# A change to a kernel

A Trainium2 kernel in Tile. Each change is traced through the code before it is run; then its result is given, and at the end why.

## The inputs

The reference program's inputs, by name, type and shape:

~~~text
x: float32 [10000, 512]
src: int32 [160000]
dst: int32 [160000]
edge_weight: float32 [160000]
L0_gnn_W: float32 [512, 512]
L0_gnn_bias: float32 [512]
L0_mix_w_qkv: float32 [1536, 512]
L0_mix_w_out: float32 [512, 512]
L0_mix_gamma: float32 [512]
L0_ffn_router_w: float32 [11, 512]
L0_ffn_W1: float32 [6, 512, 341]
L0_ffn_b1: float32 [6, 341]
L0_ffn_W2: float32 [6, 341, 512]
L0_ffn_b2: float32 [6, 512]
~~~

## The kernel

This version passes the check below. Parts that the changes do not touch are left out, as marked.

~~~python
from contextlib import ExitStack
from functools import partial
import concourse.bass as bass
import concourse.tile as tile
from concourse import mybir
from concourse._compat import with_exitstack
from concourse.masks import make_identity
F32 = mybir.dt.float32
I32 = mybir.dt.int32
AF = mybir.ActivationFunctionType
ALU = mybir.AluOpType
AX = mybir.AxisListType
PSUM = bass.MemoryType.PSUM
DRAM = bass.MemoryType.DRAM
P = 128
SQ = 32
SUB = 4
EPS = 1e-5
HEAD = 64
QSCALE = HEAD ** -0.5
PAIRED = 448
GROUP = 4
# ... lines 23 to 32 stand in the diff
LAG = 16
LEAD = 8
AHEAD = 16
NORM2 = 7.0
PARTITIONS_OF_6 = [
    (6,), (5, 1), (4, 2), (4, 1, 1), (3, 3), (3, 2, 1), (3, 1, 1, 1),
    (2, 2, 2), (2, 2, 1, 1), (2, 1, 1, 1, 1), (1, 1, 1, 1, 1, 1),
]
@with_exitstack
def gps_layer_kernel(
    ctx: ExitStack,
    tc: tile.TileContext,
    x: bass.AP,
    src: bass.AP,
    dst: bass.AP,
    edge_w: bass.AP,
    gnn_w: bass.AP,
    gnn_bias: bass.AP,
    w_qkv_t: bass.AP,
    w_out_t: bass.AP,
# ... lines 53 to 60 left out
):
    nc = tc.nc
    N, D = x.shape
    NET = src.shape[1]
    KB = D // P
    NP = router_t.shape[1]
    NE = b2.shape[0]
    HID = w1.shape[1]
# ... lines 69 to 71 left out
    NBASE = -(-((NE - 2) * F) // P)
    chunks = []
    base = 0
    while base < N:
        rows = min(P, (N - base) // SUB)
        chunks.append((base, rows))
        base += rows * SUB
    assert base == N
    NCH = len(chunks)
    def tokens(t, c):
        b, r = chunks[c]
        return t[b : b + r * SUB, :].rearrange("(p s) d -> p s d", s=SUB)
    const = ctx.enter_context(tc.tile_pool(name="const", bufs=1))
    small = ctx.enter_context(tc.tile_pool(name="small", bufs=4))
# ... lines 86 to 105 left out
    node = const.tile([P, NCH, SUB], F32, name="node")
    nc.gpsimd.iota(node, pattern=[[P * SUB, NCH], [1, SUB]], base=0, channel_multiplier=SUB,
# ... lines 108 to 111 left out
    bias_b = const.tile([P, D], F32, name="bias_b")
    nc.scalar.dma_start(bias_b, gnn_bias.to_broadcast([P, D]))
    gamma_b = const.tile([P, D], F32, name="gamma_b")
    nc.scalar.dma_start(gamma_b, gamma.to_broadcast([P, D]))
    row_of = const.tile([P, NCH, SUB], I32, name="row_of")
    stats2 = const.tile([P, NCH, SUB, 2], F32, name="stats2")
    xn_d = dram.tile([N, D], F32, name="xn_d")
    qT_d = [dram.tile([P, KB, SUB * r], F32, name=f"qT_d{c}") for c, (_, r) in enumerate(chunks)]
    z_d = [dram.tile([r, SUB, D], F32, name=f"z_d{c}") for c, (_, r) in enumerate(chunks)]
    x1_d = [dram.tile([r, SUB, D], F32, name=f"x1_d{c}") for c, (_, r) in enumerate(chunks)]
# ... lines 122 to 126 left out
    assert all(n <= NCH and w in CARRIES for n, w in AT_HAND) and CARRIES[-1] < NW
    part_d = dram.tile([ZERO_ROW + P, D], F32, name="part_d")
    by_window = part_d.rearrange("(w q) d -> w q d", q=WIN)
    def behind(inst, other):
        tc.add_manual_dep(inst.ins, other.ins.name, mybir.DependencyInfo(
            mybir.DependencyClass.NoSync, mybir.DependencyReason.SCHED_ONLY), reason="order of work")
    def row_stats(t, r, mv, on_pool=False):
        st = small.tile([P, SUB, nc.vector.BN_STATS_DIM], F32, name="st")
        for s in range(SUB):
            nc.vector.bn_stats(st[:r, s, :], t[:r, s, :])
            nc.vector.bn_aggr(mv[:r, s, :], st[:r, s, :])
        ve = small.tile([P, SUB], F32, name="ve")
# ... lines 139 to 142 left out
        root = small.tile([P, SUB], F32, name="root")
        nc.scalar.activation(root[:r], ve[:r], AF.Sqrt)
        nc.vector.reciprocal(root[:r], root[:r])
        near = small.tile([P, SUB], F32, name="near")
        nc.vector.tensor_tensor(near[:r], root[:r], root[:r], ALU.mult)
        nc.vector.scalar_tensor_tensor(near[:r], near[:r], -0.5, ve[:r], op0=ALU.mult, op1=ALU.mult)
        nc.vector.scalar_tensor_tensor(mv[:r, :, 1], near[:r], 1.5, root[:r], op0=ALU.add, op1=ALU.mult)
    def normalize(o, t, r, mv, pool=0):
        for s in range(SUB):
            (nc.vector if s < SUB - pool else nc.gpsimd).tensor_scalar(
                o[:r, s, :], t[:r, s, :], mv[:r, s, 0:1], mv[:r, s, 1:2],
                op0=ALU.subtract, op1=ALU.mult)
    def softmax_rows(q, r, s):
        q3 = q[:r, s, :].rearrange("p (h e) -> p h e", e=HEAD)
        qs = small.tile([P, D // HEAD], F32, name="qs")
        nc.vector.tensor_reduce(qs[:r], q3, axis=AX.X, op=ALU.add)
        nc.vector.reciprocal(qs[:r], qs[:r])
        nc.vector.tensor_tensor(q3, q3, qs[:r, :, None].to_broadcast([r, D // HEAD, HEAD]), ALU.mult)
    def transposed(o, t, r, psum, tag, by_act=(1, 3)):
        for kb in range(KB):
            pt = psum.tile([P, SUB * P], F32, name="pt", tag=tag)
            for s in range(SUB):
                nc.tensor.transpose(pt[:, s * r : (s + 1) * r], t[:r, s, kb * P : (kb + 1) * P],
                                    ident[:r, :r])
            (nc.scalar.copy if kb in by_act else nc.vector.tensor_copy)(
                o[:, kb, : SUB * r], pt[:, : SUB * r])
    def times(po, t, s, r, w):
        for kb in range(KB):
            nc.tensor.matmul(po[:r, :], t[:, kb, s * r : (s + 1) * r], w[:, kb, :],
                             start=kb == 0, stop=kb == KB - 1)
    psum = ctx.enter_context(tc.tile_pool(name="ps", bufs=6, space=PSUM))
# ... lines 174 to 189 left out
    def product(o, lhs, rhs, start=True, stop=True):
        n = len(lhs)
        for j in range(n):
            nc.tensor.matmul(o, lhs[j], rhs[j], start=start and j == 0, stop=stop and j == n - 1,
                             skip_group_check=True)
    def seven(keys, queries, s, r, t, t_sum, w, w_sum, between):
# ... lines 196 to 204 left out
        def times_of(lhs, rhs):
            p = psum.tile([P, D], F32, name="p7", tag="ps")[:r]
# ... lines 207 to 211 left out
        first = psum.tile([P, D], F32, name="p7", tag="ps")[:r]
        product(first, a(0, 0), b(0, 0), stop=False)
        u = small.tile([P, D], F32, name="u7", bufs=1)[:r]
        nc.scalar.copy(u, first)
# ... lines 216 to 227 left out
    io_f = {}
    held_w = {}
    def experts_weights():
        wp = held_w["pool"] = ctx.enter_context(tc.tile_pool(name="f_w", bufs=1, reuse_waits="tile"))
        w1_sb = held_w["w1"] = wp.tile([P, KB, NBASE * P], F32, name="w1_sb")
        w2_sb = held_w["w2"] = wp.tile([P, NBASE, D], F32, name="w2_sb")
        held_w["w1_sum"] = wp.tile([P, 4, KH, PAIRS * P], F32, name="w1_sum")
        b1_sb = held_w["b1"] = wp.tile([P, NF], F32, name="b1_sb")
        b2_sb = held_w["b2"] = wp.tile([NE, D], F32, name="b2_sb")
        held_w["b2_rows"] = wp.tile([P, D], F32, name="b2_b")
        rw_sb = held_w["router"] = wp.tile([P, KB, NP], F32, name="rw_sb")
        nc.scalar.dma_start(rw_sb, router_t.rearrange("(k p) d -> p k d", p=P))
        nc.scalar.dma_start(b1_sb[:, : NF - 1], b1_a)
        nc.scalar.dma_start(b1_sb[: fsz[-1], NF - 1 :], b1_b)
        nc.scalar.dma_start(b2_sb, b2)
        for j in range(KB):
            for g in range(P // SQ):
                nc.gpsimd.dma_start(w1_sb[g * SQ : (g + 1) * SQ, j, :], features(w1)[j, g, :, : NBASE * P])
        nc.gpsimd.dma_start(w2_sb, w2[: NBASE * P, :].rearrange("(f p) d -> p f d", p=P))
    def features(t):
        return t.rearrange("(g j e) h -> j g e h", g=P // SQ, j=KB)
    def rows_in(c):
        r = chunks[c][1]
        xn = io_f["in"].tile([P, SUB, D], F32, name="xn2")
        if r % SQ:
            for j in range(KB):
                for g in range(P // SQ):
                    nc.sync.dma_start(xn[:r, :, j * P + g * SQ : j * P + (g + 1) * SQ],
                                      x1_d[c][:, :, g * P + j * SQ : g * P + (j + 1) * SQ])
        else:
            squares = x1_d[c].rearrange("(b t) s (g e) -> g t s b e", t=SQ, g=P // SQ)
            by = xn[:, :, : r // SQ * P].rearrange("p s (b e) -> p s b e", e=P)
# ... lines 260 to 284 stand in the diff
        if r % SQ:
            for j in range(KB):
                pt = psum.tile([P, SUB * P], F32, name="pt", tag="ps")
                for s in range(SUB):
                    nc.tensor.transpose(pt[:, s * r : (s + 1) * r], xn[:r, s, j * P : (j + 1) * P],
                                        ident[:r, :r])
                (nc.scalar.copy if j % 2 else nc.vector.tensor_copy)(xnT[:, j, : SUB * r], pt[:, : SUB * r])
        else:
            nc.vector.transpose(
                xnT[:, :, : SUB * r].rearrange("p j (m t) -> p m j t", t=SQ),
                xn[:, :, : r // SQ * P].rearrange("p s (b j e) -> p (s b) j e", j=KB, e=SQ))
        return xnT
    def turned_in(c, xnT):
        h = 2 * chunks[c][1]
        xs = io_f["in"].tile([P, 4, KH, HALF], F32, name="xs")
        sums_for([xs[:, i, :, :h] for i in range(4)], xnT[:, :KH, :h], xnT[:, :KH, h : 2 * h],
                 xnT[:, KH:, :h], xnT[:, KH:, h : 2 * h])
        return xnT, xs
    def sums_of_weights():
        w1_sb, w1_sum = held_w["w1"], held_w["w1_sum"]
# ... lines 305 to 309 left out
    with ExitStack() as ph:
        mixing = mean_ctx.enter_context(tc.tile_pool(name="b_w", bufs=1, side="right"))
        wq = mixing.tile([P, KB, D], F32, name="wq")
        xsum = mixing.tile([P, D], F32, name="xsum")
        context = query_ctx.enter_context(tc.tile_pool(name="b_g", bufs=1, side="right"))
        G = context.tile([P, KB, D], F32, name="G")
        mix = G
        ep = edge_ctx.enter_context(tc.tile_pool(name="edge", bufs=1))
        ew = edge_ctx.enter_context(tc.tile_pool(name="edge_w", bufs=3))
# ... lines 319 to 321 left out
        xp = keys_ctx.enter_context(tc.tile_pool(name="b_xn", bufs=KEPT, side="right"))
# ... lines 323 to 326 left out
        a_io = norm_ctx.enter_context(tc.tile_pool(name="a_io", bufs=4))
        normal = []
        def normal_rows(n):
            for c in range(len(normal), min(len(normal) + n, NCH)):
                r = chunks[c][1]
                xt = (xp if c < KEPT else a_io).tile([P, SUB, D], F32, name="xn")
                nc.sync.dma_start(xt[:r], tokens(x, c))
                mv = small.tile([P, SUB, 2], F32, name="mv")
                row_stats(xt, r, mv, on_pool=True)
                minus = small.tile([P, SUB], F32, name="minus")
                nc.vector.tensor_scalar(minus[:r], mv[:r, :, 0], -1.0, None, op0=ALU.mult)
                for i in range(SUB):
                    if i % 2:
                        nc.gpsimd.tensor_scalar(xt[:r, i, :], xt[:r, i, :], mv[:r, i, 0:1], mv[:r, i, 1:2],
                                                op0=ALU.subtract, op1=ALU.mult)
                    else:
                        nc.scalar.activation(xt[:r, i, :], xt[:r, i, :], AF.Identity, bias=minus[:r, i : i + 1])
                        nc.scalar.activation(xt[:r, i, :], xt[:r, i, :], AF.Copy, scale=mv[:r, i, 1:2])
                nc.scalar.dma_start(tokens(xn_d, c), xt[:r])
                normal.append(xt)
# ... lines 347 to 364 left out
        def place_edges():
# ... lines 366 to 384 left out
                nc.vector.tensor_tensor(o[:, 2 * PAIRED :], t[:, 2 * PAIRED :], per_window[:, PAIRED:NW], op)
            by_window_of(place, bases, place, ALU.subtract)
            by_window_of(place, gap, on_w, ALU.is_equal)
            nc.vector.tensor_tensor(on_w, on_w, w_sb, ALU.mult)
            nc.vector.memset(jump[:, 0:1], 1.0)
            nc.vector.tensor_scalar(jump[:, 1:], gap[:, : NW - 1], -1.0, float(WIN), op0=ALU.mult, op1=ALU.add)
            good = tmp.tile([P, NET], F32, name="good", tag="whole")
            by_window_of(place, gap, good, ALU.is_le)
            nc.vector.scalar_tensor_tensor(good, place, 0.0, good, op0=ALU.is_ge, op1=ALU.mult)
            nc.vector.scalar_tensor_tensor(good, place, float(WIN - 1), good, op0=ALU.is_lt, op1=ALU.mult,
                                           accum_out=count[:, 0:1])
            nc.vector.tensor_scalar(good[:, :NW], gap, 0.0, None, op0=ALU.is_ge)
            nc.vector.scalar_tensor_tensor(good[:, : NW - 1], gap[:, : NW - 1], float(WIN), good[:, : NW - 1],
                                           op0=ALU.is_lt, op1=ALU.mult, accum_out=count[:, 1:2])
            for i, (n, w) in enumerate(AT_HAND):
                nc.vector.tensor_scalar(count[:, 2 + i : 3 + i], bases[:, w : w + 1],
                                        float(chunks[n][0] if n < NCH else N), None, op0=ALU.is_ge)
        ALL_GOOD = P * (NET + NW - 1 + len(AT_HAND))
        def find_rows(c, other):
# ... lines 404 to 412 stand in the diff
        def tiles_of(i):
            w = i * GROUP
            return (2 * w, 2) if w < PAIRED else (w + PAIRED, 1)
        def groups_of(n):
            return max(0, min(NQ, n // (2 * GROUP) if n < 2 * PAIRED else (n - PAIRED) // GROUP))
        def past(i, n):
            j = i + 1
            while tiles_of(j + 1)[0] < tiles_of(i + 1)[0] + n:
                j += 1
            return j
        def edges_in(i):
            t0, batch = tiles_of(i)
            n = min(GROUP * batch, NET - t0)
            m = [None] * n
            for j in range(batch):
                for h in range(GROUP):
                    k = h * batch + j
                    if k < n:
                        m[k] = pools["m"].tile([P, D], F32, name="msg")
# ... lines 432 to 440 left out
            nc.vector.tensor_tensor(
                sel[:, :n, 1:], sel[:, :n, 1:],
                w_sb[:, t0 : t0 + n, None].to_broadcast([P, n, WIN - 1]), ALU.mult)
            nc.vector.tensor_copy(sel[:, :n, 0:1], on_w[:, t0 : t0 + n, None])
            return batch, m, sel
        def edges_summed(i, batch, m, sel):
            pm = psum_e.tile([P, D], F32, name="pm")
            for j in range(batch):
                for h in range(GROUP):
                    k = h * batch + j
                    nc.tensor.matmul(pm[h * WIN : (h + 1) * WIN, :], sel[:, k, :], m[k] if k < len(m) else m[0],
                                     start=j == 0, stop=j == batch - 1, skip_group_check=True)
            part = ew.tile([P, D], F32, name="part")
            nc.scalar.copy(part, pm)
# ... lines 455 to 458 left out
        held = {"edges": []}
        def norms(i, w):
            sq = b_io.tile([P, KB, D], F32, name="sq", tag="qT")
# ... lines 462 to 466 left out
        def as_they_are():
            nc.vector.tensor_scalar(n_big, n_big, NORM2, None, op0=ALU.is_le)
            nc.vector.tensor_tensor(n_big[:, 0:1], n_big[:, 0:1], n_big[:, 1:2], ALU.mult)
# ... lines 470 to 472 left out
        def oddities():
            n_good = ew.tile([P, 1], F32, name="n_good", bufs=1)
            nc.vector.tensor_reduce(n_good, count, axis=AX.X, op=ALU.add)
            pn = psum.tile([1, 1], F32, name="pn", tag="ps")
            nc.tensor.matmul(pn, n_good, ones, start=True, stop=True)
            n = ew.tile([1, 2], F32, name="n", bufs=1)
            nc.vector.tensor_scalar(n[:, 0:1], pn, -1.0, float(ALL_GOOD), op0=ALU.mult, op1=ALU.add)
            nc.vector.tensor_scalar(n[:, 1:2], n_big[:, 0:1], -1.0, 1.0, op0=ALU.mult, op1=ALU.add)
            nc.vector.tensor_tensor(n_odd, n[:, 0:1], n[:, 1:2], ALU.add)
        def next_nodes():
            pn = psum.tile([P, NJ], F32, name="pnext", tag="ps")
            for b, (w, r) in enumerate(carries):
                nc.tensor.transpose(pn[:r, b : b + 1], bases[0:1, w + 1 : w + 1 + r], ident[0:1, 0:1])
            for b, (w, r) in enumerate(carries):
                nc.vector.tensor_copy(nexts[:r, b : b + 1], pn[:r, b : b + 1])
        def carry_loads(b):
# ... lines 489 to 493 left out
            held["loads"] = on, own
        def carry(b):
            w, r = carries[b]
            on, own = held.pop("loads")
            to = bases[:, w + 1 : w + 1 + r]
            same = ew.tile([P, P], F32, name="same", bufs=1)
            nc.vector.scalar_tensor_tensor(same[:r, :r], to[:r], nexts[:r, b : b + 1], until[:r, :r],
                                           op0=ALU.is_equal, op1=ALU.mult)
            pt = psum.tile([P, D], F32, name="pcarry", tag="ps")
            nc.tensor.matmul(pt[:r], same[:r, :r], on[:r], start=True, stop=not b)
            if b:
                last = carries[b - 1][1]
                same0 = ew.tile([P, P], F32, name="same0", bufs=1)
                nc.vector.scalar_tensor_tensor(same0[:last, :r], to[:last], bases[:last, w : w + 1],
                                               from_last[last][:last].to_broadcast([last, r]), op0=ALU.is_equal, op1=ALU.mult)
                nc.tensor.matmul(pt[:r], same0[:last, :r], held["total"][:last], start=False, stop=True)
            if b < NJ - 1:
                held["total"] = ew.tile([P, D], F32, name="total", bufs=1)
                nc.scalar.copy(held["total"][:r], pt[:r])
            nc.vector.tensor_tensor(own[:r], own[:r], pt[:r], ALU.add)
            nc.scalar.dma_start(by_window[w + 1 : w + 1 + r, 1, :], own[:r])
        done = [0, 0.0]
        EARLY_TOTAL = PRODUCT * KB * EARLY * 3 * KB
        def edges_to(stop):
            while done[0] < stop:
                i = done[0]
                while sum(len(m) for _, m, _ in held["edges"]) <= AHEAD and i + len(held["edges"]) < NQ:
                    held["edges"].append(edges_in(i + len(held["edges"])))
                edges_summed(i, *held["edges"].pop(0))
                done[0] += 1
                for b, (w, r) in enumerate(carries):
# ... lines 525 to 528 left out
        def work(us):
            done[1] += us
            if not pools:
                normal_rows(int(done[1] / EARLY_TOTAL * (NCH + 1)) + 2 - len(normal))
                return
            edges_to(groups_of(int(done[1] / PACE)))
        in_order = ph.enter_context(ExitStack())
        in_order.enter_context(tc.manual_schedule(engines={mybir.EngineType.PE}))
        def general_path():
            with ExitStack() as pb:
                fp = pb.enter_context(tc.tile_pool(name="far", bufs=1))
                kp = pb.enter_context(tc.tile_pool(name="with_max", bufs=1, side="right"))
# ... lines 541 to 544 left out
        def all_edges(fp):
# ... lines 546 to 557 left out
            with tc.For_i(0, NET) as t:
# ... lines 559 to 571 left out
                nc.vector.tensor_scalar(sel, pd, cd, cw, op0=ALU.is_equal, op1=ALU.mult)
                before = fp.tile([P, P], F32, name="before")
                seen = fp.tile([P, 1], F32, name="seen")
                nc.vector.scalar_tensor_tensor(before, pd, cd, earlier, op0=ALU.is_equal,
                                               op1=ALU.mult, accum_out=seen)
                off = fp.tile([P, 1], F32, name="off")
                nc.vector.tensor_scalar(off, cd, spare, None, op0=ALU.subtract)
                nc.vector.scalar_tensor_tensor(off, seen, 0.0, off, op0=ALU.is_equal, op1=ALU.mult)
# ... lines 580 to 588 left out
        def with_maxima(kp):
# ... lines 590 to 593 left out
            for c, (_, r) in enumerate(chunks):
                n = SUB * r
                xn = kp.tile([P, SUB, D], F32, name="xn_m")
                nc.sync.dma_start(xn[:r], tokens(xn_d, c))
                xnT = kp.tile([P, KB, SUB * P], F32, name="xnT_m")
                transposed(xnT, xn, r, psum, "ps")
                for cb in range(KB):
                    pk = psum.tile([P, SUB * P], F32, name="pk", tag="ps")
# ... lines 602 to 609 left out
                    nc.scalar.activation(kt[:, :n], pk[:, :n], AF.Exp, bias=nm, accum_out=rs)
# ... lines 611 to 613 left out
                    nc.vector.scalar_tensor_tensor(ksum[:, cb : cb + 1], ksum[:, cb : cb + 1], fade,
                                                   rs, op0=ALU.mult, op1=ALU.add)
                    pt = psum.tile([P, SUB, P], F32, name="pkt", tag="ps")
# ... lines 617 to 620 left out
                    pc = psum.tile([P, D], F32, name="pc", tag="ps")
                    for s in range(SUB):
                        nc.tensor.matmul(pc, ktok[:r, s, :], xn[:r, s, :], start=s == 0, stop=s == SUB - 1)
                    nc.vector.scalar_tensor_tensor(G[:, cb, :], G[:, cb, :], fade, pc,
                                                   op0=ALU.mult, op1=ALU.add)
                qt = kp.tile([P, SUB, D], F32, name="qt_m")
                for s in range(SUB):
                    pq = psum.tile([P, D], F32, name="pq", tag="ps")
# ... lines 629 to 636 left out
                qT = kp.tile([P, KB, SUB * P], F32, name="qT_m")
                transposed(qT, qt, r, psum, "ps")
                nc.sync.dma_start(qT_d[c], qT[:, :, :n])
# ... lines 640 to 642 left out
        def rows_of(c):
            if c < KEPT:
                return normal[c]
            xn = xp.tile([P, SUB, D], F32, name="xn")
            nc.sync.dma_start(xn[: chunks[c][1]], tokens(xn_d, c))
            return xn
        def turned_rows(c, xn):
            xnT = b_io.tile([P, KB, SUB * P], F32, name="xnT")
            transposed(xnT, xn, chunks[c][1], psum, "ps")
            return xnT
        def finish(o, ek, r, at):
            if o is ek:
                nc.vector.tensor_tensor(kacc[:r], kacc[:r], ek[:r, at, :], ALU.add)
            else:
                softmax_rows(o, r, at)
        xn = rows_of(0)
        xnT = turned_rows(0, xn)
        for c, (_, r) in enumerate(chunks):
            if c == EARLY:
                normal_rows(NCH)
# ... lines 663 to 668 stand in the diff
                                                                 reuse_waits="tile"))
            if c + 1 < NCH:
                xn_next = rows_of(c + 1)
            ek = b_io.tile([P, SUB, D], F32, name="ek")
            qt = b_io.tile([P, SUB, D], F32, name="qt")
            if c < EARLY:
                for o, w in ((ek, wk), (qt, wq)):
                    sums = []
                    for s in range(SUB):
                        po = psum.tile([P, D], F32, name="pk", tag="ps")
                        times(po, xnT, s, r, w)
                        work(KB * PRODUCT)
                        sums.append(po)
                        if c == 0 and o is ek and s < SUB - 1:
                            continue
                        if c == 0 and o is ek:
                            norms(0, wk)
                            norms(1, wq)
                            as_they_are()
                        for i, po in enumerate(sums):
                            at = s + 1 - len(sums) + i
                            nc.scalar.activation(o[:r, at, :], po[:r], AF.Exp, scale=usable[:r])
                            finish(o, ek, r, at)
# ... lines 692 to 700 left out
                    nc.scalar.activation(ek[:r, s, :], first, AF.Exp, scale=usable[:r])
                    nc.scalar.activation(ek[:r, s2, :], ek[:r, s2, :], AF.Exp, scale=usable[:r])
                    finish(ek, ek, r, s)
                    finish(ek, ek, r, s2)
                    for q in (s, s2):
                        nc.scalar.activation(qt[:r, q, :], qt[:r, q, :], AF.Exp, scale=usable[:r])
                        finish(qt, ek, r, q)
            if c + 1 < NCH:
                xnT = turned_rows(c + 1, xn_next)
            for cb in range(KB):
                pc = psum.tile([P, D], F32, name="pc", tag="ps")
                for s in range(SUB):
                    nc.tensor.matmul(pc, ek[:r, s, cb * P : (cb + 1) * P], xn[:r, s, :],
                                     start=s == 0, stop=s == SUB - 1)
                if c:
                    added = nc.vector.tensor_tensor(G[:, cb, :], G[:, cb, :], pc, ALU.add)
                else:
                    nc.vector.tensor_copy(G[:, cb, :], pc)
                work(SUB * PRODUCT)
                if cb == KB // 2 - 1:
# ... lines 721 to 731 stand in the diff
                xn = xn_next
        wvo = kvp.tile([P, 2, KB, D], F32, name="wvo", tag="wv_wo")
        wv, wo = wvo[:, 0], wvo[:, 1]
        nc.sync.dma_start(wv, w_qkv_t[:, 2 * D :].rearrange("(k p) d -> p k d", p=P))
        nc.sync.dma_start(wo, w_out_t.rearrange("(k p) d -> p k d", p=P))
        ps = psum.tile([P, KB], F32, name="pks", tag="ps")
        for cb in range(KB):
            nc.tensor.matmul(ps[:, cb : cb + 1], kacc[:, cb * P : (cb + 1) * P], ones, start=True, stop=True)
        nc.vector.tensor_copy(ksum, ps)
        edges_to(past(CARRIES[FIXED] // GROUP, LAG) + 1)
        keys_ctx.close()
        in_order.close()
        general_path()
        in_order = ph.enter_context(ExitStack())
        in_order.enter_context(tc.manual_schedule(engines={mybir.EngineType.PE}))
        with ExitStack() as pb:
            tmp = pb.enter_context(tc.tile_pool(name="c_tmp", bufs=1, side="right", reuse_waits="tile"))
            rk = small.tile([P, KB], F32, name="rk")
            nc.vector.reciprocal(rk, ksum)
            GT = tmp.tile([P, KB, D], F32, name="GT")
            transposed(GT, G, P, psum, "ps")
            edges_to(done[0] + 1)
            heads = tmp.tile([P, KB, P], F32, name="heads")
            nc.vector.memset(heads, 0.0)
            for cb in range(KB):
                pc = psum.tile([P, P], F32, name="pctx", tag="ps")
                for kb in range(KB):
                    nc.tensor.matmul(pc, GT[:, kb, cb * P : (cb + 1) * P],
                                     wv[:, kb, cb * P : (cb + 1) * P],
                                     start=kb == 0, stop=kb == KB - 1)
                for b in (0, HEAD):
                    blk = slice(b, b + HEAD)
                    nc.vector.tensor_scalar(heads[blk, cb, blk], pc[blk, blk],
                                            rk[blk, cb : cb + 1], QSCALE, op0=ALU.mult, op1=ALU.mult)
                edges_to(done[0] + 1)
                pt = psum.tile([P, P], F32, name="pht", tag="ps")
                nc.tensor.transpose(pt, heads[:, cb, :], ident)
                headsT = tmp.tile([P, P], F32, name="headsT", bufs=2)
                nc.vector.tensor_copy(headsT, pt)
                pm = psum.tile([P, D], F32, name="pmix", tag="ps")
# ... lines 772 to 777 stand in the diff
        io = query_ctx.enter_context(tc.tile_pool(name="c_io", bufs=2, side="right", reuse_waits="tile"))
        def far_enough(c):
            for n, w in AT_HAND:
                if c < n:
                    edges_to(min(NQ, past(w // GROUP, LAG + LEAD) + 1))
                    return w * WIN
            if "m" in pools:
                edges_to(NQ)
                carry_loads(NJ - 1)
                carry(NJ - 1)
                pools.clear()
                edge_ctx.close()
            return ZERO_ROW + P
        def gathered(c):
            r = chunks[c][1]
            n_rows = far_enough(c)
            at = io.tile([P, SUB, D], F32, name="at")
            for s in range(SUB):
                nc.gpsimd.indirect_dma_start(
                    out=at[:r, s, :], out_offset=None, in_=part_d[:n_rows, :],
                    in_offset=bass.IndirectOffsetOnAxis(ap=row_of[:r, c, s : s + 1], axis=0))
            if not pools and not held_w:
                experts_weights()
            return at
        def queries_in(c):
            qT = io.tile([P, KB, SUB * P], F32, name="qT", bufs=1)
            nc.sync.dma_start(qT[:, :, : SUB * chunks[c][1]], qT_d[c])
            return qT
        def rows_again(c):
            xt = io.tile([P, SUB, D], F32, name="xt")
            nc.sync.dma_start(xt[: chunks[c][1]], tokens(x, c))
            return xt
# ... lines 810 to 835 stand in the diff
                nc.vector.scalar_tensor_tensor(ot[:r, s, :], ot[:r, s, :], mv[:r, s, 0:1],
# ... lines 837 to 858 stand in the diff
                io_f["in"] = ctx.enter_context(tc.tile_pool(name="f_in", bufs=1, reuse_waits="tile"))
                io_f["squares"] = io_f["in"].tile([P, P // SQ, P], F32, name="squares")
                for b in range(P // SQ):
                    nc.vector.tensor_copy(
# ... lines 863 to 869 stand in the diff
        query_ctx.close()
    w1_sb, w1_sum = held_w["w1"], held_w["w1_sum"]
    wp, w2_sb, b1_sb, b2_sb, b2_b, rw_sb = (
        held_w[name] for name in ("pool", "w2", "b1", "b2", "b2_rows", "router"))
    last = wg
    psum_r = ctx.enter_context(tc.tile_pool(name="r_ps", bufs=1, space=PSUM, reuse_waits="tile"))
    pmean = psum_r.tile([1, D], F32, name="pmean")
    pw = wp.tile([1, NE, NP], F32, name="pw")
    nc.gpsimd.memset(pw, 0.0)
    for i, parts in enumerate(PARTITIONS_OF_6):
        for j, part in enumerate(parts):
            nc.gpsimd.memset(pw[:, j, i : i + 1], part / 6)
    iota = wp.tile([1, NP], F32, name="iota")
    nc.gpsimd.iota(iota, pattern=[[1, NP]], base=0, channel_multiplier=0,
                   allow_small_or_imprecise_dtypes=True)
    ones_row = wp.tile([1, P], F32, name="ones_row")
    nc.gpsimd.memset(ones_row, 1.0)
    owner = wp.tile([P, NF, NE], F32, name="owner")
    nc.gpsimd.memset(owner, 1.0)
# ... lines 889 to 892 left out
    mean = wp.tile([1, D], F32, name="mean")
    meanT = wp.tile([P, KB], F32, name="meanT")
    lm = wp.tile([1, 8], F32, name="lm")
    probs = wp.tile([1, NP], F32, name="probs")
    top = wp.tile([1, 2], F32, name="top")
    comb = wp.tile([1, NP], F32, name="comb")
    e_row = wp.tile([1, NE], F32, name="e_row")
    more = wp.tile([1, 1], F32, name="more")
    n_more = wp.tile([1, 1], I32, name="n_more")
    e_col = wp.tile([NE, P], F32, name="e_col")
    scale = wp.tile([P, NF], F32, name="scale")
    def mean_row():
        r = chunks[-1][1]
        nc.tensor.matmul(pmean, ones, xsum, start=True, stop=False)
# ... lines 907 to 909 left out
        nc.vector.tensor_scalar(mean, pmean, 1.0 / N, None, op0=ALU.mult)
    def mean_column():
# ... lines 912 to 915 left out
    def weights_of_experts():
# ... lines 917 to 921 left out
        nc.scalar.activation(probs, pl[0:1, :NP], AF.Exp, bias=lm[:, 0:1], accum_out=lm[:, 1:2])
        nc.vector.reciprocal(lm[:, 2:3], lm[:, 1:2])
        nc.vector.tensor_scalar(probs, probs, lm[:, 2:3], None, op0=ALU.mult)
        hot = []
        rest = probs
        for k in range(2):
            nc.vector.tensor_reduce(top[:, k : k + 1], rest, axis=AX.X, op=ALU.max)
            at = wp.tile([1, NP], F32, name=f"top_at{k}")
            nc.vector.tensor_scalar(at, rest, top[:, k : k + 1], -100.0, op0=ALU.is_equal, op1=ALU.mult)
            nc.vector.tensor_tensor(at, at, iota, ALU.add)
            first = wp.tile([1, 1], F32, name=f"first{k}")
            nc.vector.tensor_reduce(first, at, axis=AX.X, op=ALU.min)
            hk = wp.tile([1, NP], F32, name=f"hot{k}")
            nc.vector.tensor_scalar(hk, at, first, None, op0=ALU.is_equal)
            hot.append(hk)
            if k == 0:
                rest = wp.tile([1, NP], F32, name="rest")
                nc.vector.scalar_tensor_tensor(rest, hk, -2.0, probs, op0=ALU.mult, op1=ALU.add)
        nc.vector.tensor_tensor(lm[:, 3:4], top[:, 0:1], top[:, 1:2], ALU.add)
        nc.vector.reciprocal(lm[:, 4:5], lm[:, 3:4])
        nc.vector.tensor_scalar(top, top, lm[:, 4:5], None, op0=ALU.mult)
        nc.vector.tensor_scalar(comb, hot[0], top[:, 0:1], None, op0=ALU.mult)
        nc.vector.scalar_tensor_tensor(comb, hot[1], top[:, 1:2], comb, op0=ALU.mult, op1=ALU.add)
        nc.vector.tensor_tensor(pw, pw, comb[:, None, :].to_broadcast([1, NE, NP]), ALU.mult)
        nc.vector.tensor_reduce(e_row, pw, axis=AX.X, op=ALU.add)
        nc.vector.scalar_tensor_tensor(e_row, e_row, 1e-6, e_row, op0=ALU.is_gt, op1=ALU.mult)
        nc.vector.tensor_reduce(more, e_row[:, NE - 2 :], axis=AX.X, op=ALU.max)
        nc.vector.tensor_scalar(n_more, more, 0.0, None, op0=ALU.is_gt)
    def weigh(f, at):
        m = fsz[f]
        if at % 2:
            nc.scalar.activation(w2_sb[:m, at, :], w2_sb[:m, at, :], AF.Copy, scale=scale[:m, f : f + 1])
        else:
            nc.vector.tensor_scalar(w2_sb[:m, at, :], w2_sb[:m, at, :], scale[:m, f : f + 1], None, op0=ALU.mult)
    def weighed():
# ... lines 957 to 959 left out
        nc.vector.tensor_tensor(owner, owner, pe[:, None, :NE].to_broadcast([P, NF, NE]), ALU.mult)
# ... lines 961 to 967 left out
    def bias_rows():
# ... lines 969 to 975 left out
    def hidden(c, xnT, xs, between):
        r = chunks[c][1]
# ... lines 978 to 989 left out
        for p in range(PAIRS):
            q = p + PAIRS
            px, py, pz = (psum.tile([P, 2, HALF], F32, name=name, tag="ps") for name in ("px", "py", "pz"))
# ... lines 993 to 1000 left out
            nc.scalar.copy(u, px[:, 0])
# ... lines 1002 to 1018 left out
        for f in PLAIN:
            ph1 = psum.tile([P, SUB * P], F32, name="ph1", tag="ps")
# ... lines 1021 to 1024 left out
        for step in between:
            step()
        return pairs, plain
    def rows_out(c, xt, pairs, plain):
        r = chunks[c][1]
# ... lines 1030 to 1035 left out
        for s in range(SUB // 2):
# ... lines 1037 to 1041 left out
            px, py, pz = (psum.tile([P, 2, DH], F32, name=name, tag="ps") for name in ("px", "py", "pz"))
# ... lines 1043 to 1050 left out
            nc.scalar.copy(u, px[:, 0])
            nc.vector.tensor_tensor(u, u, px[:, 1], ALU.add)
            product(px[:, 0], a(1) + a_plain(s), w(1, 0) + w_plain(0), start=False)
            for i in (s, s2):
                nc.vector.tensor_tensor(xt[:r, i, :], xt[:r, i, :], b2_b[:r], ALU.add)
            v = sp.tile([P, 2, DH], F32, name="v")[:r]
            nc.vector.tensor_tensor(v, py, u[:, None, :].to_broadcast([r, 2, DH]), ALU.add)
            product(py[:, 0], a_plain(s2), w_plain(1), start=False)
            nc.vector.tensor_tensor(xt[:r, s2, DH:], xt[:r, s2, DH:], v[:, 1], ALU.add)
            nc.vector.tensor_tensor(v, v, pz, ALU.add)
            nc.vector.tensor_tensor(xt[:r, s, :DH], xt[:r, s, :DH], px[:, 0], ALU.add)
            nc.vector.tensor_tensor(xt[:r, s2, DH:], xt[:r, s2, DH:], py[:, 0], ALU.add)
            nc.vector.tensor_tensor(xt[:r, s, DH:], xt[:r, s, DH:], v[:, 0], ALU.add)
            nc.vector.tensor_tensor(xt[:r, s2, :DH], xt[:r, s2, :DH], v[:, 1], ALU.add)
            if c == NCH - 1:
                for i in (s, s2):
                    nc.sync.dma_start(tokens(out, c)[:, i, :], xt[:r, i, :])
                    nc.scalar.dma_start(z_d[c][:, i, :], xt[:r, i, :])
        if c < NCH - 1:
            nc.sync.dma_start(tokens(out, c), xt[:r])
            nc.scalar.dma_start(z_d[c], xt[:r])
    with tc.manual_schedule(engines={mybir.EngineType.PE}):
        def residual_rows(c):
# ... lines 1074 to 1086 stand in the diff
            rows_out(c, xt, *units)
            xt = nxt
    any_more = nc.values_load(n_more[0:1, 0:1], min_val=0, max_val=1)
    with tc.If(any_more > 0):
        blocks = range(NBASE, NF)
        units = HID - NBASE * P
        for j in range(KB):
            for g in range(P // SQ):
                nc.sync.dma_start(w1_sb[g * SQ : (g + 1) * SQ, j, :units], features(w1)[j, g, :, NBASE * P :])
        for f in blocks:
            m = fsz[f]
            nc.sync.dma_start(w2_sb[:m, f - NBASE, :], w2[f * P : f * P + m, :])
            weigh(f, f - NBASE)
# ... lines 1100 to 1106 stand in the diff
            nc.sync.dma_start(xt[:r], z_d[c])
            hT = []
            for f in blocks:
                m, at = fsz[f], (f - NBASE) * P
                ph1 = psum.tile([P, SUB * P], F32, name="ph1", tag="ps")
                product(ph1[:m, :n], [w1_sb[:, kb, at : at + m] for kb in range(KB)],
                        [xnT[:, kb, :n] for kb in range(KB)])
                hh = hp.tile([P, 7, HALF], F32, name=f"hh{f - NBASE}")
                hf = hh[:m, 0:2, :].rearrange("p a b -> p (a b)")
                nc.scalar.activation(hf[:, :n], ph1[:m, :n], AF.Gelu, bias=b1_sb[:m, f : f + 1])
                hT.append(hf)
            for s in range(SUB):
                po = psum.tile([P, D], F32, name="po", tag="ps")
                product(po[:r, :], [hf[:, s * r : (s + 1) * r] for hf in hT],
                        [w2_sb[: fsz[f], f - NBASE, :] for f in blocks])
                nc.vector.tensor_tensor(xt[:r, s, :], xt[:r, s, :], po[:r, :], ALU.add)
            nc.sync.dma_start(tokens(out, c), xt[:r])
def kernel(x, src, dst, edge_weight, L0_gnn_W, L0_gnn_bias, L0_mix_w_qkv, L0_mix_w_out, L0_mix_gamma,
           L0_ffn_router_w, L0_ffn_W1, L0_ffn_b1, L0_ffn_W2, L0_ffn_b2):
    import numpy as np
# ... lines 1127 to 1152 left out
    for name, a in given.items():
        a = np.ascontiguousarray(a)
        arrays[f"in_{name}"] = a
        args.append(nc.dram_tensor(f"in_{name}", a.shape, mybir.dt.from_np(a.dtype), kind="ExternalInput").ap())
    args.append(nc.dram_tensor("out_x", x.shape, F32, kind="ExternalOutput").ap())
# ... lines 1158 to 1161 left out
~~~

## The check

Each version is built for the chip and then run in the instruction-level simulator with its race detector on. The run must end, and the outputs must be finite and agree with the reference within bounds. A version can fail by a data race, a semaphore race, a deadlock, NaN or inf, wrong values, a read of memory that it has not written, or a refusal by the build. The simulator fills memory that was never written with NaN and refuses most reads of bytes that still belong to an earlier tile. Tile gives a tile its slot at its first write; tiles of one tag take their slots in the order in which the code first writes them, while other ready work may be reordered; a deadlock over slots is found when the kernel is built.

## Change 1, to the kernel above

~~~diff
--- before.py
+++ after.py
@@ -23,10 +23,10 @@
 WIN = P // GROUP
 FAR = 1.0e5
 EARLY = 3
-ROWS_TOO = [8, 11, 14]
+ROWS_SOON = 5
 KEPT = 2
 PRODUCT = 0.83
-PACE = 0.85
+PACE = 0.9
 AT_HAND = [(5, 320), (7, 384), (9, 448), (11, 512), (13, 576), (14, 640), (15, 672), (16, 704), (17, 736), (18, 756)]
 CARRIES = [0, 128, 224, 320, 384, 448, 512, 576, 640, 672, 704, 736, 756]
 FIXED = 3
@@ -260,25 +260,24 @@
             for g in range(P // SQ):
                 nc.sync.dma_start(by[g * SQ : (g + 1) * SQ], squares[g])
         return xn
-    def normalising(c, xn):
+    def stats_of_squares(st, c0):
+        n = st.shape[2]
+        pst = psum.tile([P, P // SQ, n, SUB, 2], F32, name="pst", tag="ps")
+        for b in range(P // SQ):
+            nc.tensor.matmul(pst[:, b], io_f["squares"][:, b], stats2[:, c0 : c0 + n], start=True, stop=True,
+                             skip_group_check=True)
+        nc.scalar.copy(st, pst)
+    def normalising(c, xn, st):
         r = chunks[c][1]
-        if r % SQ:
-            def normal(s):
+        def normal(s):
+            if r % SQ:
                 nc.scalar.activation(xn[:r, s, :], xn[:r, s, :], AF.Identity,
                                      bias=stats2[:r, c, s, 0:1], scale=stats2[:r, c, s, 1:2])
-            return [partial(normal, s) for s in range(SUB)]
-        st = small.tile([P, r // SQ, SUB, 2], F32, name="st_sq")
-        def stats():
-            pst = psum.tile([P, r // SQ, SUB, 2], F32, name="pst", tag="ps")
-            for b in range(r // SQ):
-                nc.tensor.matmul(pst[:, b], io_f["squares"][:, b], stats2[:, c], start=True, stop=True,
-                                 skip_group_check=True)
-            nc.scalar.copy(st, pst)
-        def normal(s):
+                return
             for b in range(r // SQ):
                 nc.scalar.activation(xn[:, s, b * P : (b + 1) * P], xn[:, s, b * P : (b + 1) * P], AF.Identity,
                                      bias=st[:, b, s, 0:1], scale=st[:, b, s, 1:2])
-        return [stats] + [partial(normal, s) for s in range(SUB)]
+        return [partial(normal, s) for s in range(SUB)]
     def rows_turned(c, xn):
         r = chunks[c][1]
         xnT = io_f["in"].tile([P, KB, SUB * P], F32, name="xnT")
@@ -404,9 +403,11 @@
             at = ew.tile([P, SUB], F32, name="at")
             for s in range(SUB):
                 past = ew.tile([P, NW], F32, name="past", bufs=1)
-                behind(nc.vector.scalar_tensor_tensor(
+                scan = nc.vector.scalar_tensor_tensor(
                     past, bases[:, :NW], node[:, c, s : s + 1], jump,
-                    op0=ALU.is_le, op1=ALU.mult, accum_out=at[:, s : s + 1]), other)
+                    op0=ALU.is_le, op1=ALU.mult, accum_out=at[:, s : s + 1])
+                if other:
+                    behind(scan, other)
             nc.vector.tensor_tensor(at, at, node[:, c], ALU.add)
             nc.vector.tensor_scalar(row_of[:, c], at, float(ZERO_ROW), None, op0=ALU.min)
         pools = {}
@@ -663,6 +664,8 @@
                 place_edges()
                 next_nodes()
                 oddities()
+                for soon in range(ROWS_SOON):
+                    find_rows(soon, None)
                 norm_ctx.close()
                 done[1] = -6 * PACE
                 pools["m"] = edge_ctx.enter_context(tc.tile_pool(name="edge_m", bufs=24,
@@ -721,11 +724,9 @@
                     qT = b_io.tile([P, KB, SUB * P], F32, name="qT")
                     transposed(qT, qt, r, psum, "ps")
                     nc.scalar.dma_start(qT_d[c], qT[:, :, : SUB * r])
-            if c >= EARLY:
+            if c >= ROWS_SOON:
                 find_rows(c, added)
-                if c in ROWS_TOO:
-                    find_rows(ROWS_TOO.index(c), added)
-            elif c == EARLY - 2:
+            if c == EARLY - 2:
                 for inst in sums_for([kq_sum[:, i] for i in range(4)], wk[:, :KH], wq[:, :KH], wk[:, KH:], wq[:, KH:]):
                     behind(inst, added)
             if c + 1 < NCH:
@@ -772,6 +773,7 @@
                 nc.tensor.matmul(pm, headsT, wo[:, cb, :], start=True, stop=True)
                 nc.scalar.copy(mix[:, cb, :], pm)
         kv_ctx.close()
+        done[1] = max(done[1], tiles_of(done[0])[0] * PACE)
         wg = wq
         nc.sync.dma_start(wg, gnn_w.rearrange("(k p) d -> p k d", p=P))
         nc.vector.memset(xsum, 0.0)
@@ -810,26 +812,21 @@
         def put_out(us):
             if pools:
                 work(us)
-        qT = queries_in(0)
-        xt_next = rows_again(0)
-        for c, (_, r) in enumerate(chunks):
-            xt = xt_next
-            ot = io.tile([P, SUB, D], F32, name="ot")
+        held["at"] = None
+        def attention(c, beside):
+            r = chunks[c][1]
+            qT = queries_in(c)
+            xt = rows_again(c)
+            ot = io.tile([P, SUB, D], F32, name="ot", bufs=3)
             for s in range(SUB):
                 if s == SUB - 1:
-                    aT = io.tile([P, KB, SUB * P], F32, name="aT", bufs=1)
-                    transposed(aT, at, r, psum, "ps", by_act=range(KB))
-                    if c + 1 < NCH:
-                        at = gathered(c + 1)
+                    beside()
                 po = psum.tile([P, D], F32, name="po", tag="ps")
                 times(po, qT, s, r, mix)
                 put_out(KB * PRODUCT)
                 if c == s == 0:
-                    at = gathered(0)
+                    held["at"] = gathered(0)
                 nc.scalar.copy(ot[:r, s, :], po[:r, :])
-            if c + 1 < NCH:
-                qT = queries_in(c + 1)
-                xt_next = rows_again(c + 1)
             mv = small.tile([P, SUB, 2], F32, name="mv")
             row_stats(ot, r, mv)
             for s in range(SUB):
@@ -837,22 +834,36 @@
                                                gamma_b[:r], op0=ALU.subtract, op1=ALU.mult)
                 nc.vector.scalar_tensor_tensor(ot[:r, s, :], ot[:r, s, :], mv[:r, s, 1:2],
                                                xt[:r, s, :], op0=ALU.mult, op1=ALU.add)
+            return ot
+        ot_next = attention(0, lambda: None)
+        for c, (_, r) in enumerate(chunks):
+            ot, at = ot_next, held["at"]
+            aT = io.tile([P, KB, SUB * P], F32, name="aT", bufs=1)
+            def nodes_rows():
+                transposed(aT, at, r, psum, "ps", by_act=range(KB))
+                if c + 1 < NCH:
+                    held["at"] = gathered(c + 1)
+            if c + 1 < NCH:
+                ot_next = attention(c + 1, nodes_rows)
+            else:
+                nodes_rows()
+            et = at
             for s in range(SUB):
                 po = psum.tile([P, D], F32, name="pg", tag="ps")
                 times(po, aT, s, r, wg)
                 put_out(KB * PRODUCT)
-                nc.vector.tensor_tensor(xt[:r, s, :], po[:r, :], bias_b[:r], ALU.add)
-            nc.vector.scalar_tensor_tensor(ot[:r], xt[:r], 0.0, ot[:r], op0=ALU.max, op1=ALU.add)
+                nc.vector.tensor_tensor(et[:r, s, :], po[:r, :], bias_b[:r], ALU.add)
+            nc.vector.scalar_tensor_tensor(ot[:r], et[:r], 0.0, ot[:r], op0=ALU.max, op1=ALU.add)
             nc.sync.dma_start(x1_d[c], ot[:r])
             mv = stats2[:, c]
             row_stats(ot, r, mv)
-            nt = xt if c < NCH - 1 else wg
+            nt = et if c < NCH - 1 else wg
             normalize(nt, ot, r, mv)
             nc.vector.scalar_tensor_tensor(mv[:r, :, 0], mv[:r, :, 0], -1.0, mv[:r, :, 1],
                                            op0=ALU.mult, op1=ALU.mult)
             if c < NCH - 1:
                 for s in range(SUB):
-                    nc.vector.tensor_tensor(xsum[:r], xsum[:r], xt[:r, s, :], ALU.add)
+                    nc.vector.tensor_tensor(xsum[:r], xsum[:r], et[:r, s, :], ALU.add)
             if c == NCH - 3:
                 sums_of_weights()
             if c == NCH - 2:
@@ -863,7 +874,9 @@
                         io_f["squares"][:, b].rearrange("k (g t) -> k g t", t=SQ),
                         ident[:, None, b * SQ : (b + 1) * SQ].to_broadcast([P, P // SQ, SQ]))
                 xn = rows_in(0)
-                for step in normalising(0, xn):
+                st = small.tile([P, P // SQ, 1, SUB, 2], F32, name="st_sq", bufs=1)
+                stats_of_squares(st, 0)
+                for step in normalising(0, xn, st[:, :, 0]):
                     step()
                 turn = turned_in(0, rows_turned(0, xn))
         in_order.close()
@@ -1074,13 +1087,17 @@
             xt = fp.tile([P, SUB, D], F32, name="xt", bufs=2)
             nc.sync.dma_start(xt[: chunks[c][1]], x1_d[c])
             return xt
-        router = [lambda: None, mean_row, mean_column, weights_of_experts, weighed, bias_rows]
+        st_all = wp.tile([P, P // SQ, NCH, SUB, 2], F32, name="st_all")
+        def all_stats():
+            for c0, c1 in ((0, NCH // 2), (NCH // 2, NCH)):
+                stats_of_squares(st_all[:, :, c0:c1], c0)
+        router = [all_stats, mean_row, mean_column, weights_of_experts, weighed, bias_rows]
         xt = residual_rows(0)
         for c in range(NCH):
             if c + 1 < NCH:
                 xn = rows_in(c + 1)
                 nxt = residual_rows(c + 1)
-            steps = normalising(c + 1, xn) if c + 1 < NCH else []
+            steps = normalising(c + 1, xn, st_all[:, :, c + 1]) if c + 1 < NCH else []
             units = hidden(c, *turn, router + steps if c == 0 else steps)
             if c + 1 < NCH:
                 turn = turned_in(c + 1, rows_turned(c + 1, xn))
@@ -1100,7 +1117,7 @@
         for c, (_, r) in enumerate(chunks):
             n = SUB * r
             xn = rows_in(c)
-            for step in normalising(c, xn):
+            for step in normalising(c, xn, st_all[:, :, c]):
                 step()
             xnT = rows_turned(c, xn)
             xt = fp.tile([P, SUB, D], F32, name="xt", bufs=2)
~~~

### Trace

1. The hunks in order.
   - Constants: `ROWS_TOO` goes, `ROWS_SOON = 5` comes, and `PACE` moves from 0.85 to 0.9.
   - `stats_of_squares(st, c0)` is new. It takes a `pst` tile of tag "ps", runs one matmul per block `b` over `stats2[:, c0 : c0 + n]`, and makes one ScalarE copy. `normalising` takes `st` as an argument.
   - `find_rows` accepts `other=None`. Rows 0 to 4 are found right after `oddities()`, and chunks from 5 on are found in their own trip.
   - `done[1]` is raised before the second stage.
   - The node stage is skewed: `attention(c + 1, nodes_rows)` runs before the rest of chunk c, `ot` gets bufs=3, and `et = at` takes over the role of `xt`.
   - `st_sq` becomes a bufs=1 tile of one chunk. `st_all` `[P, 4, NCH, SUB, 2]` is new in `wp` and is filled by `all_stats`. Both expert passes read it.

2. Coverage of `row_of`. Old: trips c >= 3 found their own chunk, and trips 8, 11, 14 added 0, 1, 2. New: `for soon in range(ROWS_SOON)` writes 0 to 4, and `if c >= ROWS_SOON` writes 5 to NCH-1. Each chunk is covered once. The early calls stand after `place_edges()`, which writes `jump` and uses `bases`, and `node` comes from the iota. With `other` None, only the scheduling edge is absent, and Tile still tracks the data dependences. The `elif` became `if c == EARLY - 2`, trip 1, where `added` exists because c is nonzero. This place closes.

3. `done[1] = max(done[1], tiles_of(done[0])[0] * PACE)`. Afterwards `groups_of(int(done[1] / PACE))` gives about `done[0]`. Should rounding give one less, `while done[0] < stop` does nothing. No edge group is skipped, because `far_enough` still calls `edges_to` before each gather until `edges_to(NQ)` has run. Only the pace changes.

4. Do the closures bind the right chunk? In trip 0, `nodes_rows` uses the loop's `c`=0, `r`, `aT` and `at` = `held["at"]`, and it is called inside `attention(1, ...)` before any of these are rebound. The parameter `c` of `attention` is a separate name. `attention(0, lambda: None)` performs `held["at"] = gathered(0)` under `if c == s == 0`, so `at` exists in trip 0. In the last trip `nodes_rows()` is called directly and gathers nothing. The bindings hold.

5. Could the skew deadlock slots?
   - `at` has two slots. Trip 0 transposes `at`(0), then `gathered(1)` takes slot 1. `et`=`at`(0) is last read by the `xsum` adds of trip 0. `gathered(2)`, in trip 1, takes slot 0 after those adds in code order. A middle trip c=8 has the same shape.
   - `aT` has one slot. `aT`(1) is first written inside `attention(2)`, after `times(po, aT, s, r, wg)` of trip 0 in PE order.
   - `qT` has one slot. `qT`(c+1) follows the four `times` of chunk c, which ended in the earlier attention call.
   - `ot` has at most two live tiles and three slots. `xt` is finished within its own attention call.
   
   No cycle appears.

6. Does the overwrite of `at` meet a pending reader? `et[:r, s, :]` is written after `transposed(aT, at, ...)` read it, and Tile tracks that WAR. All later reads use `[:r]`. `nt` is `wg` in the last trip, after its last matmul read, as `mean_row` needs.

7. Shapes of `stats_of_squares`. The passing code treats short chunks separately with `if r % SQ`, and `AT_HAND` reaches 18, so NCH is at least 18. Taking N = 10000 as a worked size gives 19 chunks of 128 rows (9728 tokens) and one of 272/4 = 68 rows, so NCH = 20. `all_stats` calls c0=0 with n=10 and c0=10 with n=10. `pst` is 4·10·4·2 = 320 fp32 = 1280 bytes, within a 2 KiB bank. Each matmul writes 80 columns at `pst[:, b]`. Four start=True groups share the bank, but each is a single matmul on disjoint columns and accumulates nothing later. The Trainium skill's PSUM page says first_mm clears bits and not data, so the sums survive. The ScalarE copy reads PSUM and writes SBUF, which is legal.

8. Who writes the right-hand operand? `stats2[:, c0 : c0 + n]` spans all 128 partitions of every chunk. The printed writers are `mv = stats2[:, c]` with `row_stats(ot, r, mv)`, whose writes are `mv[:r, s, :]` and `mv[:r, :, 1]`, and then the update of `mv[:r, :, 0]`. For chunks 0 to 18, r = 128 and everything is written. For chunk 19, r = 68, so partitions 68 to 127 of `stats2[:, 19]` are not written by any of these lines.

9. Did the old code read those partitions? It read `stats2[:, c]` only after `if r % SQ: ... return`. With 68 % 32 = 4, chunk 19 returned first and used `stats2[:r, c, s, 0:1]`. No initialisation was needed. The new second call has c0 = 10, n = 10 and includes chunk 19 with no test on r. The tile is declared plainly as `stats2 = const.tile([P, NCH, SUB, 2], ...)`. A few neighbouring lines are left out, no printed line fills the tile, and the change adds no fill.

10. Is the bad part harmless? The four matmuls contract over 128 partitions, so the NaN fill in partitions 68 to 127, if the read were let through, would enter every output partition of chunk 19's eight columns, because 0·NaN is NaN. Other chunks' columns stay clean. `normalising` for r=68 takes the `stats2[:r]` path and never uses `st_all[:, :, 19]`, so the final output would be finite. The matmul still reads unwritten SBUF. The check objects to the read itself.

11. The early call `stats_of_squares(st, 0)` has n=1 and r=128, written in full in trip 0. `st_all` is filled in `hidden(0, ...)` through `router + steps`, with `all_stats` first and before `normalising(1)`. The conditional pass reads `st_all` afterwards. Only chunk 19's columns are at fault.

12. Space: `ot` adds 4·D·4 bytes (8 KiB at D=512) and `st_all` adds 4·20·8·4 = 2560 bytes. The pool totals cannot be formed from the printed lines, so a refusal is possible but not shown.

13. Weighing. The skewed loop, the moved `find_rows` calls and the PSUM tile close. The read of partitions past r of the last chunk's `stats2` happens on every schedule once the last chunk is short. It should be met as a read of never-written memory, with NaN on the way as the alternative description. What could save the version is a fill in an unprinted line.

Verdict before the run: it reads memory that it has not written, or goes out of bounds (chance of passing: 16 in 100).

### Result

The version read memory that it had not written, or went out of bounds.

~~~text
RuntimeError: Attempt to read data for sbuf tensor stats2_101 (id: 21) accessed memory that's partially uninitialized
~~~

## Trying a fix

Steps 8 and 9 already found this fault. The message's `stats2_101` (id: 21) is the tile `stats2`, and "partially uninitialized" fits the short last chunk in the second call of `all_stats`. The message gives no partitions. A fill at allocation covers every full-height read.

~~~diff
--- before.py
+++ after.py
@@ -116,4 +116,5 @@
     row_of = const.tile([P, NCH, SUB], I32, name="row_of")
     stats2 = const.tile([P, NCH, SUB, 2], F32, name="stats2")
+    nc.gpsimd.memset(stats2, 0.0)
     xn_d = dram.tile([N, D], F32, name="xn_d")
     qT_d = [dram.tile([P, KB, SUB * r], F32, name=f"qT_d{c}") for c, (_, r) in enumerate(chunks)]
~~~

The memset gives all partitions of `stats2` a finite value before `row_stats` overwrites rows `:r`, and Tile orders those writes and the matmul reads. It adds no tile, slot or PSUM use. The short chunk's columns of `st_all` become finite and stay unused by `normalising`. The run got past the build, so slot and space refusals are unlikely. What remains is a fault in the expert pass that this read hid, such as wrong values or a race. Chance of passing: 88 in 100.

The patched version passed the check.

The run confirms that a fill of `stats2` closes the refused read, with nothing hidden behind it; the patched version was not run on a chip. Since the fill covers the whole tile, the run does not locate the unwritten part: the last chunk rests on the code. The patch makes the read defined, gives up no part of the change, and adds a write. By the printed code it only quiets the check: the filled values reach only the last chunk's columns of `st_all`, which `normalising` does not use, so the outputs are the same without it. Leaving a ragged last chunk out of the batched calls would remove the read itself.

## Why change 1 failed

That the simulator refuses a matmul's read of memory never written, as here, is a rule of the check, and it holds whether or not the result is used. Before the change, the test `if r % SQ` kept a ragged chunk away from the full-height read and gave it `stats2[:r, c, s, 0:1]`.

By the printed code, a chip running the version without the fill would give the same outputs. Output columns of a matmul do not mix, so stale bytes reach only the last chunk's columns, which no printed line reads from `st_all`.

The trace in hindsight. Steps 8 and 9 decided it, and they hold: the printed writes stop at `:r`, and the old ragged branch returned before any full-height read. Step 10 rightly confined the bad values to unused columns. Steps 7 to 12 used N = 10000, the first dimension of `x` in the inputs, hence NCH = 20 and r = 68. Step 9 left open a fill in an unprinted line; the message settles that no fill covered the whole tile. The build finished, so step 12's space doubt and step 5's slot doubt are closed. The patched version keeps the skewed loop, the moved `find_rows` calls and the batched statistics, and it passed with them together; none was tested alone.

To carry over. When a per-chunk read guarded by a test on the row count is batched over all chunks, compare its partition range with what the last, short chunk's writers cover, even if the extra results are never used.
